# Retimed norm, rank, step-size and state turns of the trunk's tick schedule, with reordered ScalarE work and initial scan loads

A Trainium2 kernel in raw Bass, reviewed for correctness before it was run.

## The reference

~~~python
import numpy as np
import jax
import jax.numpy as jnp
def _softmax(x, axis=-1):
    return jax.nn.softmax(x, axis=axis)
def _gelu(x):
    return jax.nn.gelu(x, approximate=True)
def _silu(x):
    return jax.nn.silu(x)
def _sigmoid(x):
    return jax.nn.sigmoid(x)
def _layernorm(x, axis=-1, eps=1e-05):
    m = jnp.mean(x, axis=axis, keepdims=True)
    v = jnp.var(x, axis=axis, keepdims=True)
    return (x - m) / jnp.sqrt(v + eps)
def _scatter_add(tgt, idx, src, axis=0):
    return tgt.at[idx].add(src)
def _segment_sum(src, seg, n):
    return jax.ops.segment_sum(src, seg, n)
kernel_name = 'mk_seq_postln_d2_jaxref_r4_021953'
def setup_inputs(seed: int=0):
    np.random.seed(seed)
    _w = jnp.asarray
    def _L0_attn_setup():
        import jax, jax.numpy as jnp
        import numpy as np
        EPS = 1e-05
        CHUNK = 128
        def lightning_attn(q, k, v, ld, chunk=CHUNK):
            b, n, h, d = q.shape
            nc = n // chunk
            idx = jnp.arange(chunk)
            diff = idx[:, None] - idx[None, :]
            mask = diff >= 0
            D = jnp.exp(ld[:, None, None] * jnp.where(mask, diff, 0)) * mask
            q_decay = jnp.exp(ld[None, :] * (idx + 1)[:, None])
            k_decay = jnp.exp(ld[None, :] * (chunk - 1 - idx)[:, None])
            chunk_decay = jnp.exp(ld * chunk)
            qc = jnp.moveaxis(q.reshape(b, nc, chunk, h, d), 1, 0)
            kc = jnp.moveaxis(k.reshape(b, nc, chunk, h, d), 1, 0)
            vc = jnp.moveaxis(v.reshape(b, nc, chunk, h, d), 1, 0)
            def step(S, inp):
                qb, kb, vb = inp
                scores = jnp.einsum('bchd,bshd->bhcs', qb, kb) * D[None]
                o_intra = jnp.einsum('bhcs,bshd->bchd', scores, vb)
                o_inter = jnp.einsum('bchd,bhde->bche', qb, S) * q_decay[None, :, :, None]
                S_new = chunk_decay[None, :, None, None] * S + jnp.einsum('bshd,bshe->bhde', kb * k_decay[None, :, :, None], vb)
                return (S_new, o_intra + o_inter)
            S0 = jnp.zeros((b, h, d, d), dtype=q.dtype)
            S_final, oc = jax.lax.scan(step, S0, (qc, kc, vc))
            out = jnp.moveaxis(oc, 0, 1).reshape(b, n, h, d)
            return (out, S_final)
        def group_rmsnorm_fused_gate(o, gate, w, num_heads):
            b, n, d = o.shape
            hd = d // num_heads
            o = o * jax.nn.sigmoid(gate)
            og = o.reshape(b, n, num_heads, hd)
            og = og * jax.lax.rsqrt(jnp.mean(og * og, axis=-1, keepdims=True) + EPS)
            return og.reshape(b, n, d) * w
        key = jax.random.key(seed)
        ks = jax.random.split(key, 10)
        B, N, D, H = (2, 1024, 512, 16)
        HD = D // H
        s = 1.0 / np.sqrt(D)
        x = jax.random.normal(ks[0], (B, N, D), dtype=jnp.float32)
        log_decay = -jax.random.uniform(ks[1], (H,), dtype=jnp.float32, minval=0.01, maxval=1.0)
        Wq = jax.random.normal(ks[2], (D, D), dtype=jnp.float32) * s
        Wk = jax.random.normal(ks[3], (D, D), dtype=jnp.float32) * s
        Wv = jax.random.normal(ks[4], (D, D), dtype=jnp.float32) * s
        Wo = jax.random.normal(ks[5], (D, D), dtype=jnp.float32) * s
        Wg1 = jax.random.normal(ks[6], (D, HD), dtype=jnp.float32) * s
        Wg2 = jax.random.normal(ks[7], (HD, D), dtype=jnp.float32) / np.sqrt(HD)
        norm_w = jnp.ones((D,), dtype=jnp.float32)
        return {'x': x, 'log_decay': log_decay, 'Wq': Wq, 'Wk': Wk, 'Wv': Wv, 'Wo': Wo, 'Wg1': Wg1, 'Wg2': Wg2, 'norm_w': norm_w}
    _L0_attn_in = _L0_attn_setup()
    def _L0_ffn_setup():
        import jax, jax.numpy as jnp
        import numpy as np
        B, S, D, H = (4, 512, 512, 2048)
        def fwht(x):
            orig_shape = x.shape
            n = orig_shape[-1]
            x = x.reshape(-1, n)
            h = 1
            while h < n:
                xb = x.reshape(-1, n // (2 * h), 2, h)
                a = xb[:, :, 0, :]
                b = xb[:, :, 1, :]
                x = jnp.stack([a + b, a - b], axis=2).reshape(-1, n)
                h *= 2
            scale = jnp.asarray(1.0 / np.sqrt(n), dtype=x.dtype)
            return (x * scale).reshape(orig_shape)
        key = jax.random.key(seed)
        kx, k1, k2, k3 = jax.random.split(key, 4)
        x = jax.random.normal(kx, (B, S, D), dtype=jnp.float32)
        W1 = jax.random.normal(k1, (H, D), dtype=jnp.float32) * (1.0 / np.sqrt(D))
        W2 = jax.random.normal(k2, (D, H), dtype=jnp.float32) * (1.0 / np.sqrt(H))
        W3 = jax.random.normal(k3, (H, D), dtype=jnp.float32) * (1.0 / np.sqrt(D))
        return {'x': x, 'W1': W1, 'W2': W2, 'W3': W3}
    _L0_ffn_in = _L0_ffn_setup()
    def _L1_attn_setup():
        import jax, jax.numpy as jnp
        import numpy as np
        DIM = 512
        DT_RANK = 64
        DIM_INNER = 512
        D_STATE = 32
        B_SZ = 4
        L = 512
        def _selective_scan(u, delta, A, Bm, Cm, D_param):
            def step(h, inp):
                delta_t, B_t, C_t, u_t = inp
                dA = jnp.exp(delta_t[:, :, None] * A[None])
                dBu = (delta_t * u_t)[:, :, None] * B_t[:, None, :]
                h = dA * h + dBu
                y_t = jnp.einsum('bdn,bn->bd', h, C_t)
                return (h, y_t)
            b = u.shape[0]
            h0 = jnp.zeros((b, A.shape[0], A.shape[1]), dtype=u.dtype)
            xs = (jnp.moveaxis(delta, 1, 0), jnp.moveaxis(Bm, 1, 0), jnp.moveaxis(Cm, 1, 0), jnp.moveaxis(u, 1, 0))
            _, ys = jax.lax.scan(step, h0, xs)
            y = jnp.moveaxis(ys, 0, 1)
            return y + u * D_param[None, None, :]
        key = jax.random.key(seed)
        ks = jax.random.split(key, 6)
        x = jax.random.normal(ks[0], (B_SZ, L, DIM), dtype=jnp.float32)
        z = jax.random.normal(ks[1], (B_SZ, L, DIM_INNER), dtype=jnp.float32)
        W_bc = jax.random.normal(ks[2], (DT_RANK + 2 * D_STATE, DIM), dtype=jnp.float32) * DIM ** (-0.5)
        W_dt = jax.random.normal(ks[3], (DIM_INNER, DT_RANK), dtype=jnp.float32) * DT_RANK ** (-0.5)
        b_dt = jax.random.normal(ks[4], (DIM_INNER,), dtype=jnp.float32) * 0.1
        A_log = jnp.log(jnp.tile(jnp.arange(1, D_STATE + 1, dtype=jnp.float32), (DIM_INNER, 1)))
        D_param = jnp.ones((DIM_INNER,), dtype=jnp.float32)
        return {'x': x, 'z': z, 'W_bc': W_bc, 'W_dt': W_dt, 'b_dt': b_dt, 'A_log': A_log, 'D_param': D_param}
    _L1_attn_in = _L1_attn_setup()
    def _L1_ffn_setup():
        import jax, jax.numpy as jnp
        import numpy as np
        HIDDEN = 512
        INTER = 2048
        BATCH, LOCAL_SEQ = (2, 1024)
        key = jax.random.key(seed)
        k1, k2, k3 = jax.random.split(key, 3)
        h_shard = jax.random.normal(k1, (BATCH, LOCAL_SEQ, HIDDEN), dtype=jnp.float32)
        w_gate_up = jax.random.normal(k2, (2 * INTER, HIDDEN), dtype=jnp.float32) * 0.02
        w_down = jax.random.normal(k3, (HIDDEN, INTER), dtype=jnp.float32) * 0.02
        return {'h_shard': h_shard, 'w_gate_up': w_gate_up, 'w_down': w_down}
    _L1_ffn_in = _L1_ffn_setup()
    _d = {'L0_attn_x': _L0_attn_in['x'], 'L0_attn_log_decay': _L0_attn_in['log_decay'], 'L0_attn_Wq': _L0_attn_in['Wq'], 'L0_attn_Wk': _L0_attn_in['Wk'], 'L0_attn_Wv': _L0_attn_in['Wv'], 'L0_attn_Wo': _L0_attn_in['Wo'], 'L0_attn_Wg1': _L0_attn_in['Wg1'], 'L0_attn_Wg2': _L0_attn_in['Wg2'], 'L0_attn_norm_w': _L0_attn_in['norm_w'], 'L0_ffn_W1': _L0_ffn_in['W1'], 'L0_ffn_W2': _L0_ffn_in['W2'], 'L0_ffn_W3': _L0_ffn_in['W3'], 'L1_attn_z': _L1_attn_in['z'], 'L1_attn_W_bc': _L1_attn_in['W_bc'], 'L1_attn_W_dt': _L1_attn_in['W_dt'], 'L1_attn_b_dt': _L1_attn_in['b_dt'], 'L1_attn_A_log': _L1_attn_in['A_log'], 'L1_attn_D_param': _L1_attn_in['D_param'], 'L1_ffn_w_gate_up': _L1_ffn_in['w_gate_up'], 'L1_ffn_w_down': _L1_ffn_in['w_down']}
    _x0 = _d['L0_attn_x']
    _d['L0_attn_x'] = jax.random.normal(jax.random.fold_in(jax.random.key(seed), 1), (2, 1024, 512), dtype=_x0.dtype)
    del _x0
    return _d
def reference(L0_attn_x, L0_attn_log_decay, L0_attn_Wq, L0_attn_Wk, L0_attn_Wv, L0_attn_Wo, L0_attn_Wg1, L0_attn_Wg2, L0_attn_norm_w, L0_ffn_W1, L0_ffn_W2, L0_ffn_W3, L1_attn_z, L1_attn_W_bc, L1_attn_W_dt, L1_attn_b_dt, L1_attn_A_log, L1_attn_D_param, L1_ffn_w_gate_up, L1_ffn_w_down):
    def _L0_attn_ref(x, log_decay, Wq, Wk, Wv, Wo, Wg1, Wg2, norm_w):
        import jax, jax.numpy as jnp
        import numpy as np
        EPS = 1e-05
        CHUNK = 128
        def lightning_attn(q, k, v, ld, chunk=CHUNK):
            b, n, h, d = q.shape
            nc = n // chunk
            idx = jnp.arange(chunk)
            diff = idx[:, None] - idx[None, :]
            mask = diff >= 0
            D = jnp.exp(ld[:, None, None] * jnp.where(mask, diff, 0)) * mask
            q_decay = jnp.exp(ld[None, :] * (idx + 1)[:, None])
            k_decay = jnp.exp(ld[None, :] * (chunk - 1 - idx)[:, None])
            chunk_decay = jnp.exp(ld * chunk)
            qc = jnp.moveaxis(q.reshape(b, nc, chunk, h, d), 1, 0)
            kc = jnp.moveaxis(k.reshape(b, nc, chunk, h, d), 1, 0)
            vc = jnp.moveaxis(v.reshape(b, nc, chunk, h, d), 1, 0)
            def step(S, inp):
                qb, kb, vb = inp
                scores = jnp.einsum('bchd,bshd->bhcs', qb, kb) * D[None]
                o_intra = jnp.einsum('bhcs,bshd->bchd', scores, vb)
                o_inter = jnp.einsum('bchd,bhde->bche', qb, S) * q_decay[None, :, :, None]
                S_new = chunk_decay[None, :, None, None] * S + jnp.einsum('bshd,bshe->bhde', kb * k_decay[None, :, :, None], vb)
                return (S_new, o_intra + o_inter)
            S0 = jnp.zeros((b, h, d, d), dtype=q.dtype)
            S_final, oc = jax.lax.scan(step, S0, (qc, kc, vc))
            out = jnp.moveaxis(oc, 0, 1).reshape(b, n, h, d)
            return (out, S_final)
        def group_rmsnorm_fused_gate(o, gate, w, num_heads):
            b, n, d = o.shape
            hd = d // num_heads
            o = o * jax.nn.sigmoid(gate)
            og = o.reshape(b, n, num_heads, hd)
            og = og * jax.lax.rsqrt(jnp.mean(og * og, axis=-1, keepdims=True) + EPS)
            return og.reshape(b, n, d) * w
        b, n, d = x.shape
        H = log_decay.shape[0]
        hd = d // H
        q = jax.nn.silu(jnp.einsum('bnd,de->bne', x, Wq).reshape(b, n, H, hd))
        k = jax.nn.silu(jnp.einsum('bnd,de->bne', x, Wk).reshape(b, n, H, hd))
        v = jax.nn.silu(jnp.einsum('bnd,de->bne', x, Wv).reshape(b, n, H, hd))
        o, _ = lightning_attn(q, k, v, log_decay)
        o = o.reshape(b, n, d)
        gate = jnp.einsum('bnk,kd->bnd', jnp.einsum('bnd,dk->bnk', x, Wg1), Wg2)
        o = group_rmsnorm_fused_gate(o, gate, norm_w, H)
        return jnp.einsum('bnd,de->bne', o, Wo)
    def _L0_ffn_ref(x, W1, W2, W3):
        import jax, jax.numpy as jnp
        import numpy as np
        B, S, D, H = (4, 512, 512, 2048)
        def fwht(x):
            orig_shape = x.shape
            n = orig_shape[-1]
            x = x.reshape(-1, n)
            h = 1
            while h < n:
                xb = x.reshape(-1, n // (2 * h), 2, h)
                a = xb[:, :, 0, :]
                b = xb[:, :, 1, :]
                x = jnp.stack([a + b, a - b], axis=2).reshape(-1, n)
                h *= 2
            scale = jnp.asarray(1.0 / np.sqrt(n), dtype=x.dtype)
            return (x * scale).reshape(orig_shape)
        up_gate = jnp.einsum('bsd,hd->bsh', x, W1)
        up_lin = jnp.einsum('bsd,hd->bsh', x, W3)
        hidden = jax.nn.silu(up_gate) * up_lin
        hidden = fwht(hidden)
        out = jnp.einsum('bsh,dh->bsd', hidden, W2)
        return out
    def _L1_attn_ref(x, z, W_bc, W_dt, b_dt, A_log, D_param):
        import jax, jax.numpy as jnp
        import numpy as np
        DIM = 512
        DT_RANK = 64
        DIM_INNER = 512
        D_STATE = 32
        B_SZ = 4
        L = 512
        def _selective_scan(u, delta, A, Bm, Cm, D_param):
            def step(h, inp):
                delta_t, B_t, C_t, u_t = inp
                dA = jnp.exp(delta_t[:, :, None] * A[None])
                dBu = (delta_t * u_t)[:, :, None] * B_t[:, None, :]
                h = dA * h + dBu
                y_t = jnp.einsum('bdn,bn->bd', h, C_t)
                return (h, y_t)
            b = u.shape[0]
            h0 = jnp.zeros((b, A.shape[0], A.shape[1]), dtype=u.dtype)
            xs = (jnp.moveaxis(delta, 1, 0), jnp.moveaxis(Bm, 1, 0), jnp.moveaxis(Cm, 1, 0), jnp.moveaxis(u, 1, 0))
            _, ys = jax.lax.scan(step, h0, xs)
            y = jnp.moveaxis(ys, 0, 1)
            return y + u * D_param[None, None, :]
        A = -jnp.exp(A_log)
        deltaBC = jnp.einsum('bld,od->blo', x, W_bc)
        dt_r = deltaBC[..., :DT_RANK]
        Bm = deltaBC[..., DT_RANK:DT_RANK + D_STATE]
        Cm = deltaBC[..., DT_RANK + D_STATE:]
        dt = jnp.einsum('blr,dr->bld', dt_r, W_dt)
        delta = jax.nn.softplus(dt + b_dt[None, None, :])
        y = _selective_scan(x, delta, A, Bm, Cm, D_param)
        return y
    def _L1_ffn_ref(h_shard, w_gate_up, w_down):
        import jax, jax.numpy as jnp
        import numpy as np
        HIDDEN = 512
        INTER = 2048
        BATCH, LOCAL_SEQ = (2, 1024)
        batch, local_seq, hidden = h_shard.shape
        gate_up = jnp.einsum('bsh,oh->bso', h_shard, w_gate_up)
        gate, up = jnp.split(gate_up, 2, axis=-1)
        h = jax.nn.silu(gate) * up
        out = jnp.einsum('bsi,hi->bsh', h, w_down)
        return out
    x = L0_attn_x
    x = _layernorm(x + _L0_attn_ref(x, L0_attn_log_decay, L0_attn_Wq, L0_attn_Wk, L0_attn_Wv, L0_attn_Wo, L0_attn_Wg1, L0_attn_Wg2, L0_attn_norm_w), axis=-1)
    x = _layernorm(x + _L0_ffn_ref(x, L0_ffn_W1, L0_ffn_W2, L0_ffn_W3), axis=-1)
    x = _layernorm(x + _L1_attn_ref(x, L1_attn_z, L1_attn_W_bc, L1_attn_W_dt, L1_attn_b_dt, L1_attn_A_log, L1_attn_D_param), axis=-1)
    x = _layernorm(x + _L1_ffn_ref(x, L1_ffn_w_gate_up, L1_ffn_w_down), axis=-1)
    return x
_drawn_inputs = setup_inputs
def setup_inputs(seed=0):
    import zlib
    import numpy as np
    out = dict(_drawn_inputs(seed))
    spreads = {'L0_attn_norm_w': (1.0, 0.2), 'L1_attn_D_param': (1.0, 0.2)}
    factors = {}
    for name, (base, spread) in spreads.items():
        noise = np.random.default_rng([zlib.crc32(name.encode()), seed]).standard_normal(out[name].shape)
        drawn = base * np.exp(spread * noise) if base else spread * noise
        out[name] = jnp.asarray(drawn.astype(out[name].dtype))
    for name, factor in factors.items():
        out[name] = (out[name] * factor).astype(out[name].dtype)
    return out
~~~

## The kernel before

This version passed the check below.

Parts that the change does not touch are left out, as marked.

~~~python
from contextlib import ExitStack
import concourse.bass as bass
from concourse import mybir
F32 = mybir.dt.float32
F32R = mybir.dt.float32r
BF16 = mybir.dt.bfloat16
I32 = mybir.dt.int32
ALU = mybir.AluOpType
ACT = mybir.ActivationFunctionType
P = 128
D = 512
KD = D // P
BATCH, SEQ = 2, 1024
TOK = BATCH * SEQ
TT = 512
NT = TOK // TT
TILES_PER_SEQ = SEQ // TT
HID = 2048
NH, HD = 16, 32
HPT = P // HD
CH = 128
CPT = TT // CH
NS = 32
RK = 64
EPS = 1e-5
EXP_TANH = "exp_and_others"
LOG_EXP = "natural_log_exp_and_others"
HC = 4
NC = HID // P
UNITS = NC // HC
SW = 64
NSL = D // SW
E_DIFF, E_POS, E_MASK, E_REV = (i * P for i in range(4))
EW = E_REV + 1
C_ID, C_HEAD, C_HAD, C_SUM = (i * P for i in range(4))
C_EPS = 4 * P
CW = C_EPS + 1
SLOTS = 3
class Prog:
    def __init__(self, nc, ctx):
        self.nc, self.ctx = nc, ctx
    def sb(self, name, shape, dt=F32):
        return self.ctx.enter_context(self.nc.sbuf_tensor(name, shape, dt))
    def ps(self, name, shape, dt=F32):
        return self.ctx.enter_context(self.nc.psum_tensor(name, shape, dt))
    def sem(self, name):
        return self.nc.alloc_semaphore(name)
# ... lines 48 to 76 left out
def attention_phase(nc, joint, w13a, en, cn, w13b, w13x, x_dram, aw_d, ld_tok, ld_feat, ld_cols, wg1_d, wg2_d, nw_d, w2n, w2h):
    with ExitStack() as ctx:
# ... lines 79 to 141 left out
        FIRST = (["q"] * KD + ["had0"] * 2 + ["k"] * KD + ["v"] * CPT + ["gate"] * KD + ["had1"] * 2
                 + ["kT"] * CPT)
        SECOND = (["q"] * KD + ["had0"] * 2 + ["norm"] * KD + ["k"] * KD + ["v"] * CPT + ["gate"] * KD
                  + ["had1"] * 2 + ["kT"] * CPT + ["wo"] * KD)
        NEXT = (["mp"] + ["q"] * 2 + ["mb"] + ["q"] * 2 + ["had0"] * 2 + ["vp"] + ["norm"] * KD + ["vb"] + ["k"] * KD
                + ["v"] * CPT + ["gate"] * KD + ["had1"] * 2 + ["kT"] * CPT + ["wo"] * KD)
        TAIL = ["norm"] * KD + ["wo"] * KD
        PER_ROUND = [FIRST, SECOND] + [NEXT] * (NT - 2) + [TAIL]
        ITEMS = sum(PER_ROUND, [])
        STAGES = NC.bit_length() - 1
        BF = 2 * STAGES
# ... lines 153 to 171 left out
        ROUNDS = [Round(t) for t in range(NT + 1)]
        BLOCKS = 2 * NC
# ... lines 174 to 181 left out
        with nc.Block() as block:
# ... lines 183 to 429 left out
            def _(act):
# ... lines 431 to 576 left out
                HEADS = [(j, m) for j in range(HPT) for m in range(KD)]
# ... lines 578 to 712 left out
                    dve.wait_ge(s_st, (CPT + 1) * t + 1)
                    for c in range(CPT):
                        n = CPT * t + c
                        for j in range(HPT):
                            dve.wait_ge(s_sc, HPT * n + j + 1)
                            dve.tensor_tensor(pr[:, j], scores[j], dmask[:, j], ALU.mult).then_inc(s_pr, 1)
                        dve.wait_ge(s_u, n + 1)
                        for m in range(KD):
                            mm = dve.scalar_tensor_tensor(out=st[:, m], in0=st[:, m], scalar=cdec[:, m:m + 1],
                                                          in1=u_ps[:, m], op0=ALU.mult, op1=ALU.add)
                        mm.then_inc(s_st, 1)
                        dve.wait_ge(s_o, n + 1)
                        gated = sig[:, :, c * CH:(c + 1) * CH]
                        dve.scalar_tensor_tensor(out=gated, in0=gated, scalar=1.0, in1=o_ps[:, :, :],
                                                 op0=ALU.add, op1=ALU.mult).then_inc(s_og, 1)
                        dve.wait_ge(s_st, n + t + 2)
                for rd in ROUNDS:
                    body(rd)
QD = P // NS
QB = 32 // QD
JB = P // 32
SPO = JB * QB
NO = NT * KD
STEPS = NO * SPO
BY_POOL = JB - 1
NO_STEP = -10 ** 6
PIECES = 6 * HC
PER_PASS = UNITS * PIECES
CHUNKS = 2 * NT * NC
LAST_UNIT = 2 * NT * UNITS - 1
FIRST_TICK = -24
SCAN_TICK, SCAN_SPAN = 118, 536
LAST_TICK = 2 * NT * PER_PASS + 24
ALONE = (UNITS, LAST_UNIT + 1)
DOWN_PIECES = [(m, part) for m in range(KD) for part in range(HC // 2)]
PIECE_AT, GATE_END, UP_END, DOWN_END = {}, {}, {}, {}
def put(tick, kind, unit, which):
    PIECE_AT[tick] = kind, unit, which
    if kind == "down":
        if which[1] == HC // 2 - 1:
            DOWN_END[unit, which[0]] = tick
    elif which % 4 == 1:
        GATE_END[HC * unit + which // 4] = tick
    elif which % 4 == 3:
        UP_END[HC * unit + which // 4] = tick
for u_ in range(LAST_UNIT + 2):
    t_ = PIECES * u_
    if u_ in ALONE:
        down_at_ = list(range(2 * KD))
        order_ = sorted(DOWN_PIECES, key=lambda d: d[1])
    else:
        down_at_ = [4 * m + 2 + part for m, part in DOWN_PIECES]
        order_ = DOWN_PIECES
    if u_:
        for pos_, d_ in zip(down_at_, order_):
            put(t_ + pos_, "down", u_ - 1, d_)
    if u_ <= LAST_UNIT:
        for i_, pos_ in enumerate(pos for pos in range(PIECES) if pos not in down_at_):
            put(t_ + pos_, "gate_up", u_, i_)
ADD_TICK = {key: tick + (key[0] + 1 not in ALONE) for key, tick in DOWN_END.items()}
ADD_AT = {tick: key for key, tick in ADD_TICK.items()}
NORM_TILE = (2, 3, 0, 1, 0, 2, 3, 1, 0, 2, 1, 3, 2, 3)
NORM_SCRATCH = (1, 1, 0, 1, 1, 0, 1, 1, 0, 0, 1, 1, 0, 0)
PASSES_BEFORE_NORM = (0, 0, 1, 2, 2, 3, 4, 4, 5, 5, 6, 6, 7, 7)
NORM_WIDE = (2, 2, 2, 2, 1, 2, 2, 1, 1, 1, 1, 2, 2, 2)
NORM_BEFORE_FFN = (None, None, 0, 1, 4, 7, 9, 11)
NORM_AFTER_SCAN = NORM_BEFORE_FFN[NT:]
NORM_BEFORE_SCAN = (2, 3, 5, 6)
NORM_AT_END = (8, 10, 12, 13)
AT_ONCE = (NORM_BEFORE_SCAN[0], NORM_AT_END[-1])
ZERO_MEAN = NORM_BEFORE_SCAN + NORM_AT_END
WITH_MEAN = [e for e in range(len(NORM_TILE)) if e not in ZERO_MEAN]
PASS_BEFORE = {e: p for es, first in ((NORM_BEFORE_SCAN, 0), (NORM_AT_END, NT)) for p, e in enumerate(es, first)}
MEAN_PARTS_TICK = {0: 8, 1: 41, 4: 269, 7: 449, 9: 537, 11: 660}
MEAN_TICK = {0: 11, 1: 43, 4: 273, 7: 453, 9: 541, 11: 660}
VAR_PARTS_TICK = (19, 48, 105, 210, 281, 306, 402, 461, 498, 549, 594, 663, 690, 777)
VAR_TICK = (22, 53, 105, 212, 283, 308, 404, 465, 500, 551, 596, 663, 692, 777)
SPLIT_TICK = (FIRST_TICK, 84, 163, 282, 374, 469, 556, 665)
RANK_TICK = (106, 215, 312, 408)
DT_TICK = ((107, 109, 111, 112), (216, 221, 225, 229), (317, 321, 325, 329), (413, 417, 421, 425))
STATES_TICK = ((113, 114), (233, 235), (330, 332), (426, 428))
SOFT_TICK = ((108, (0,)), (114, (1, 2, 3)))
LOG_TICK = (None, 230, 331, 427)
PARTS_TICK = ((109, 123, 132, 141), (231, 240, 249, 258), (332, 342, 352, 362), (428, 436, 443, 450))
PARTS_STEPS = (0, 1, 2, 1, 3, 4, 5, 7)
PARTS_STEPS_FIRST = (0, 0, 0, 0, 0, 0, 0, 1)
PRE_TICK = (34, 58, 66, 74, 82) + tuple(126 + 22 * i for i in range(NC - 5))
def at_tick(ticks):
    return {tick: i for i, tick in enumerate(ticks)}
def at_tick_by_m(ticks, step=None):
    return {tick + (0 if step is None else (PARTS_STEPS if t or m else PARTS_STEPS_FIRST)[step]): (t, m)
            for t, row in enumerate(ticks) for m, tick in enumerate(row)}
def stretch(start, width):
    return [start + k // width for k in range(KD)]
MEAN_PARTS_AT = {tick: e for e, tick in MEAN_PARTS_TICK.items()}
MEAN_AT = {tick: e for e, tick in MEAN_TICK.items()}
VAR_PARTS_AT, VAR_AT = at_tick(VAR_PARTS_TICK), at_tick(VAR_TICK)
CENTRE_AT, SQUARE_AT, SCALE_AT, FIRST_SQUARE = {}, {}, {}, {}
for e_, w_ in enumerate(NORM_WIDE):
    if e_ in ZERO_MEAN:
        squares_ = [ADD_TICK[PASS_BEFORE[e_] * UNITS + UNITS - 1, k] + 1 for k in range(KD)]
    else:
        squares_ = stretch(MEAN_TICK[e_] + 3 - w_ + (w_ == 1), w_)
        for k_, tick_ in enumerate(stretch(MEAN_TICK[e_] + 1, w_)):
            CENTRE_AT.setdefault(tick_, []).append((e_, k_))
    FIRST_SQUARE[e_] = squares_[0]
    for k_, tick_ in enumerate(squares_):
        SQUARE_AT.setdefault(tick_, []).append((e_, k_))
    for k_, tick_ in enumerate([VAR_TICK[e_]] * KD if e_ in AT_ONCE else stretch(VAR_TICK[e_] + 1, w_)):
        SCALE_AT.setdefault(tick_, []).append((e_, k_))
SCALE_TICK_END = {e: VAR_TICK[e] if e in AT_ONCE else VAR_TICK[e] + 1 + (KD - 1) // w for e, w in enumerate(NORM_WIDE)}
SPLIT_AT = {b_ + k_: (p_, k_) for p_, b_ in enumerate(SPLIT_TICK) if p_ for k_ in range(KD)}
RANK_AT = at_tick(RANK_TICK)
RANK_COPY_AT = {tick + (t > 0): t for t, tick in enumerate(RANK_TICK)}
DT_AT = at_tick_by_m(DT_TICK)
STATES_AT = at_tick_by_m(STATES_TICK)
SIZE_AT, INPUT_AT, HIGH_AT, DELTA_STORE_AT, REST_AT, MID_AT, LOW_AT, PARTS_STORE_AT = (
    at_tick_by_m(PARTS_TICK, step) for step in range(8))
SOFT_AT = {tick: (0, ms) for tick, ms in SOFT_TICK}
EXP_AT = {tick if t_ or ms == (0,) else DT_TICK[0][KD - 1]: (t_, ms) for tick, (t_, ms) in SOFT_AT.items()}
EXP_AT.update({tick + 1: (t_, (m_,)) for tick, (t_, m_) in DT_AT.items() if t_})
LOG_AT = {LOG_TICK[t_] + min(m_, 2): (t_, (2, 3) if m_ == 2 else (m_,)) for t_ in range(1, NT) for m_ in range(KD - 1)}
NORM_IN_SCAN = [e for e, tick in enumerate(VAR_TICK) if SCAN_TICK <= tick < SCAN_TICK + SCAN_SPAN - 1]
LOG_TABLE_AT = [VAR_TICK[e] for e in NORM_IN_SCAN] + [tick for tick in LOG_TICK if tick]
TANH_TABLE_AT = [VAR_TICK[e] + 1 for e in NORM_IN_SCAN] + [tick + 3 for tick in LOG_TICK if tick]
PRE_AT = at_tick(PRE_TICK)
TANH_AT, HIDDEN_AT, H_SPLIT_AT = ({tick + n: idx for idx, tick in ends.items()}
                                  for ends, n in ((GATE_END, 1), (UP_END, 1), (UP_END, 2)))
W13_HIGH_AT = {UP_END[idx - 2] + 1: idx for idx in range(2, NC)}
RAW13_AT = {tick + 2: idx + 2 for tick, idx in W13_HIGH_AT.items() if idx + 2 < NC}
W2_HIGH_AT = {PIECES * u + tick: HC * u + c for u in range(UNITS) for c, tick in enumerate((1, 4, 9, 12) if u else (3, 9, 13, 18))}
RAW2_AT = {tick + 2: idx + 2 for tick, idx in W2_HIGH_AT.items() if idx + 2 < NC}
W13_STORE_AT = {tick + 3: idx for tick, idx in W13_HIGH_AT.items()}
W13_LOAD_AT = {}
W2_LOAD_AT = {}
for idx_ in range(NC, CHUNKS):
    for branch_, ends_ in enumerate((GATE_END, UP_END)):
        W13_LOAD_AT.setdefault(ends_[idx_ - 2] + 1, []).append((idx_, branch_))
for u_ in range(UNITS, LAST_UNIT + 1):
    for m_ in range(KD):
        W2_LOAD_AT.setdefault(DOWN_END[u_ - 1 - (u_ == UNITS), m_] + 1, []).append((u_, m_))
PARTS_BEFORE_NORM = [sum(low < FIRST_SQUARE[e] for low in LOW_AT) for e in range(len(NORM_TILE))]
def bank_of(name, key):
    if name == "down":
        return key[1] if key[0] + 1 in ALONE else 0
    return 3 if name in ("mean_parts", "mean", "var_parts", "var") and key == NORM_AFTER_SCAN[-1] else 0
TURN, TURNS = {}, [0, 0, 0, 0]
for tick_ in range(FIRST_TICK, LAST_TICK):
    for name_, at_ in (("mean_parts", MEAN_PARTS_AT), ("mean", MEAN_AT), ("var_parts", VAR_PARTS_AT), ("var", VAR_AT), ("rank", RANK_AT), ("states", STATES_AT), ("dt", DT_AT)):
        if tick_ in at_:
            b_ = bank_of(name_, at_[tick_])
            TURN[name_, at_[tick_]] = TURNS[b_]
            TURNS[b_] += 1
    if tick_ in ADD_AT:
# ... lines 867 to 869 left out
def step_at(tick):
    n = tick - SCAN_TICK
    if n < 0:
        return n
# ... lines 874 to 899 left out
def trunk_phase(nc, joint, w13a, w2a, w13x, w2b, sel_d, ysel_d, bsel_d, wall_d, wdt_d, fp_d, al_d, out):
    w2x = nc.dram_tensor("w2_split", (2, UNITS, KD, P, HC, 2, P), F32, kind="Internal").ap()
    parts_d = nc.dram_tensor("delta_x_parts", (NO, P, 3, TT), BF16, kind="Internal").ap()
    delta_d = nc.dram_tensor("delta", (NO, QB * QD, JB, TT), F32, kind="Internal").ap()
    ND, NU, NB, NH, NC_, NR, LAG = 2, 2, 2, 6, 7, 6, 4
    W13, RH = 2, 6
    with ExitStack() as ctx:
# ... lines 907 to 986 left out
        with nc.Block() as block:
            @block.sync
            def _(sp):
# ... lines 990 to 1020 left out
                    sp.dma_start(w13[idx % W13][:, branch].bitcast(F32), w13x[layer, c, branch])\
                      .then_inc(s_in13[branch][idx % W13], 16)
                def w2_load(unit, m):
                    layer = unit // UNITS // NT
                    sp.wait_ge(s_y, KD * (unit - 1 - (unit == UNITS)) + m + 1)
                    if unit < 2 * UNITS:
                        sp.wait_ge(s_st2[unit - UNITS], 16 * HC)
                    if unit == UNITS:
                        sp.wait_ge(s_st2[UNITS - 2], 16 * HC)
                    if layer:
                        sp.wait_ge(s_bs, 16 * NC)
                    sp.dma_start(w2[:, m].bitcast(F32), w2x[layer, unit % UNITS, m]).then_inc(s_in2[m], 16)
                def pre_load(c):
                    if c:
                        sp.wait_ge(s_bo, c)
                    sp.dma_start(pre[:, 0], w2b[:, c]).then_inc(s_bl, 16)
                def pre_store(c):
                    sp.wait_ge(s_bo, c + 1)
                    sp.dma_start(w2x[1, c // HC, :, :, c % HC].rearrange("m p s t -> p m (s t)"),
                                 pre_hl.rearrange("p m s t -> p m (s t)")).then_inc(s_bs, 16)
                def delta_store(t, m):
                    n = KD * t + m
                    sp.wait_ge(s_de, n + 1)
                    sp.dma_start(delta_d[n].rearrange("d j t -> j d t"), delta_of(t)[:, m]).then_inc(s_ds, 16)
                def parts_store(t, m):
                    n = KD * t + m
                    sp.wait_ge(s_p3, n + 1)
                    sp.dma_start(parts_d[n], parts[:, :, :]).then_inc(s_wr, 16)
                    sp.wait_ge(s_ds, 16 * (n + 1))
                def stack_load(o):
                    sp.wait_ge(s_wr, 16 * (o + 1))
                    if o >= 2:
                        sp.wait_ge(s_uu, SPO * (o - 1) + 1)
                    for i in range(3):
                        sp.dma_start(stk[i * 32:(i + 1) * 32, o % 2],
                                     parts_d[o, :, i].rearrange("(j d) t -> d j t", j=JB)).then_inc(s_ld[o % 2], 16)
                def delta_load(pair):
                    s = 2 * pair
                    o, r, j = place(s)
                    if s >= NR:
                        sp.wait_ge(s_da, s - NR + 2)
                    rows = delta_d[o, r * QD:(r + 1) * QD, j:j + 2].rearrange("d j t -> d (j t)")
                    sp.dma_start(dring[:, s % NR:s % NR + 2].rearrange("p j t -> p (j t)"),
                                 rows.unsqueeze(0).to_broadcast([NS, QD, 2 * TT])).then_inc(s_dr[pair % (NR // 2)], 16)
                def tile_out(e):
                    t = NORM_TILE[e]
                    for k in range(KD):
                        sp.wait_ge(s_x, KD * e + k + 1)
                        sp.dma_start(out[:, k, tok(t)], x[:, k, tok(t)]).then_inc(s_out, 16)
                constants()
                for tick in range(FIRST_TICK, LAST_TICK):
                    s = step_at(tick)
                    if s >= 0 and s % 2 == 0 and s + NR < STEPS:
                        delta_load((s + NR) // 2)
                    if tick in RAW13_AT:
                        raw13_load(RAW13_AT[tick])
                    if tick in W13_STORE_AT:
                        w13_store(W13_STORE_AT[tick])
                    if tick in RAW2_AT:
                        raw2_load(RAW2_AT[tick])
                    if tick - 3 in W2_HIGH_AT:
                        w2_store(W2_HIGH_AT[tick - 3])
                    for idx, branch in W13_LOAD_AT.get(tick, ()):
                        w13_load(idx, branch)
                    for unit, m in W2_LOAD_AT.get(tick, ()):
                        w2_load(unit, m)
                    if tick - 9 in PRE_AT:
                        pre_store(PRE_AT[tick - 9])
                    if tick in PRE_AT:
                        pre_load(PRE_AT[tick])
                    if tick in PARTS_STORE_AT:
                        parts_store(*PARTS_STORE_AT[tick])
                        if PARTS_STORE_AT[tick] == (0, 0):
                            stack_load(0)
                            for pair in range(NR // 2):
                                delta_load(pair)
                    if tick in DELTA_STORE_AT:
                        delta_store(*DELTA_STORE_AT[tick])
                    o, step = divmod(s, SPO)
                    if s >= 0 and step == 20 and o + 1 < NO:
                        stack_load(o + 1)
                    for e in NORM_AT_END:
                        if tick == SCALE_TICK_END[e]:
                            tile_out(e)
                sp.wait_ge(s_out, 16 * NT * KD)
            @block.tensor
            def _(pe):
                def gate_up(unit, i, half):
                    c, branch, k = i // 4, i // 2 % 2, i % 2 * 2 + half
                    idx = HC * unit + c
                    f = unit // UNITS
                    slot = f % 2
                    if i % 2 == 0 and half == 0:
                        if idx < NC:
                            pe.wait_ge(s_lo13, idx + 1)
                        else:
                            pe.wait_ge(s_in13[branch][idx % W13], 16 * ((idx - NC) // W13 + 1))
                    if unit % UNITS == 0 and c == 0 and branch == 0:
                        pe.wait_ge(s_xl, KD * f + k + 1)
                    if k == 0 and idx:
                        if branch == 0:
                            pe.wait_ge(s_sg, idx)
                        else:
                            pe.wait_ge(s_h, idx)
                    ks = slice(k * P, (k + 1) * P)
                    mm = three_passes(pe, (gate, up)[branch][:, :], w13[idx % W13][:, branch, 0, ks],
                                      w13[idx % W13][:, branch, 1, ks], xh[:, slot, k], xl[:, slot, k], k == 0, k == KD - 1)
                    if k == KD - 1:
                        mm.then_inc((s_g, s_u)[branch], 1)
                def down(unit, m, c):
                    idx = HC * unit + c
                    if c == 0:
                        if unit == LAST_UNIT:
                            pe.wait_ge(s_hs, STEPS)
                        pe.wait_ge(s_bank[bank_of("down", (unit, m))], TURN["down", (unit, m)])
                        if unit >= UNITS:
                            pe.wait_ge(s_in2[m], 16 * (unit - UNITS + 1))
                    if m == 0:
                        pe.wait_ge(s_hl, idx + 1)
                        if unit < UNITS:
                            pe.wait_ge(s_lo2, idx + 1)
                    mm = three_passes(pe, bank_for("down", (unit, m)), w2_of(unit)[:, m, c, 0], w2_of(unit)[:, m, c, 1],
                                      hh[:, idx % RH], hl[:, idx % RH], c == 0, c == HC - 1)
                    if c == HC - 1:
                        mm.then_inc(s_y, 1)
                def ffn(tick, half):
                    if tick in PIECE_AT and tick > UP_END[0]:
                        kind, unit, which = PIECE_AT[tick]
                        if kind == "down":
                            down(unit, which[0], 2 * which[1] + half)
                        else:
                            gate_up(unit, which, half)
                def mean_parts(e):
                    t = NORM_TILE[e]
                    pe.wait_ge(s_bank[bank_of("mean_parts", e)], TURN["mean_parts", e])
                    if e == 0:
                        pe.wait_ge(s_cm, 2)
                    if e in NORM_AFTER_SCAN:
                        pe.wait_ge(s_yo, KD * (t + 1))
                    for k in range(KD):
                        mm = pe.matmul(bank_for("mean_parts", e)[k * HD:(k + 1) * HD, :], ones[:, 0:HD], x[:, k, tok(t)],
                                       tile_position=(0, k * HD))
                    mm.then_inc(s_mp, 1)
                def mean_of(e):
                    pe.wait_ge(s_bank[bank_of("mean", e)], TURN["mean", e])
                    pe.matmul(bank_for("mean", e), ones[:, 0:P], mean[:, :]).then_inc(s_m, 1)
                def var_parts(e):
                    pe.wait_ge(s_bank[bank_of("var_parts", e)], TURN["var_parts", e])
                    for k in range(KD):
                        pe.wait_ge(s_q, KD * e + k + 1)
                        mm = pe.matmul(bank_for("var_parts", e)[k * HD:(k + 1) * HD, :], ones[:, 0:HD], squares_of(e)[:, k],
                                       tile_position=(0, k * HD))
                    mm.then_inc(s_vp, 1)
# ... lines 1174 to 1192 left out
                def bank_turn(tick, half):
                    if tick in MEAN_PARTS_AT and half == 0:
                        mean_parts(MEAN_PARTS_AT[tick])
                    if tick in MEAN_AT and half == (tick in MEAN_PARTS_AT):
                        mean_of(MEAN_AT[tick])
                    if tick in VAR_PARTS_AT and half == 0:
                        var_parts(VAR_PARTS_AT[tick])
                    if tick in VAR_AT and half == (tick in VAR_PARTS_AT):
                        var_of(VAR_AT[tick])
                    if tick in RANK_AT:
# ... lines 1203 to 1254 left out
            def _(act):
# ... lines 1256 to 1302 left out
                def mean_copy(e):
                    act.wait_ge(s_m, WITH_MEAN.index(e) + 1)
                    act.copy(mean[:, :], bank_for("mean", e)).then_inc(s_bank[bank_of("mean", e)], 1)
                def var_parts(e):
                    act.wait_ge(s_vp, e + 1)
                    if e:
                        act.wait_ge(s_x, KD * e)
                    act.mul(rstd[:, :], bank_for("var_parts", e), HD / D).then_inc(s_bank[bank_of("var_parts", e)], 1)
                def inverse_root(e):
                    if e not in AT_ONCE and e not in NORM_IN_SCAN:
# ... lines 1313 to 1340 left out
                def rank_copy(t):
                    act.wait_ge(s_rm, t + 1)
                    act.copy(rbc[:, :], bank[:, :]).then_inc(s_bank[0], 1)
                def states_copy(t, i):
                    act.wait_ge(s_bc, 2 * t + i + 1)
                    if t >= 2:
                        act.wait_ge(s_hc, KD * SPO * (t - 1))
                    act.copy((brep, crep)[i][:, t % 2], bank[:, :]).then_inc(s_bank[0], 1)
                def dt_take(t, m):
                    act.wait_ge(s_dt, KD * t + m + 1)
                    if m == 0:
                        act.wait_ge(s_u, NC * (t + 1))
                    act.activation(soft_of(t)[:, m], bank[:, :], ACT.Abs, bias=bdt[:, m:m + 1]).then_inc(s_ab, 1)
                    act.activation(delta_of(t)[:, m], bank[:, :], ACT.Relu, bias=bdt[:, m:m + 1]).then_inc(s_bank[0], 1)
                def soft_exp(t, ms):
                    n, part = KD * t + ms[-1] + 1, soft_of(t)[:, ms[0]:ms[-1] + 1]
                    act.wait_ge(s_ab, n)
                    act.activation(part, part, ACT.Exp, scale=-1.0).then_inc(s_ex, len(ms))
                def soft_log(t, ms):
                    n, part = KD * t + ms[-1] + 1, soft_of(t)[:, ms[0]:ms[-1] + 1]
                    act.preload_act_table_set(LOG_EXP)
                    act.wait_ge(s_ex, n)
                    act.activation(part, part, ACT.Ln, bias=1.0).then_inc(s_so, len(ms))
                    act.preload_act_table_set(EXP_TANH)
                def log_only(t, ms):
                    n, part = KD * t + ms[-1] + 1, soft_of(t)[:, ms[0]:ms[-1] + 1]
                    act.wait_ge(s_ex, n)
                    act.activation(part, part, ACT.Ln, bias=1.0).then_inc(s_so, len(ms))
                def part_high(t, m):
                    n = KD * t + m
                    act.wait_ge(s_du, n + 1)
                    if n:
                        act.wait_ge(s_wr, 16 * n)
                    act.copy(parts[:, 0], soft_of(t)[:, m]).then_inc(s_p0, 1)
                def part_mid(t, m):
                    act.wait_ge(s_p1, KD * t + m + 1)
                    act.copy(parts[:, 1], soft_of(t)[:, m]).then_inc(s_p2, 1)
                def decay(s):
                    pair = s // 2
                    if s % 2 == 0:
                        act.wait_ge(s_dr[pair % (NR // 2)], 16 * (pair // (NR // 2) + 1))
                    if s >= ND:
                        act.wait_ge(s_hs, s - ND + 1)
                    act.activation(da[:, s % ND], dring[:, s % NR], ACT.Exp,
                                   scale=a[:, column(s):column(s) + 1]).then_inc(s_da, 1)
                def copy_input(quad):
                    i = spread_turn(JB * quad + BY_POOL)
                    act.wait_ge(s_uu, i + 1)
                    if quad >= 2:
                        act.wait_ge(s_dp, quad - 1)
                    act.copy(us[:, quad % 2], uu[:, input_bank(JB * quad + BY_POOL)]).then_inc(s_us, 1)
                def carry(s):
                    act.wait_ge(s_hs, s + 2)
                    act.copy(last[:, column(s):column(s) + 2], hs[:, s % NH:s % NH + 2, TT - 1]).then_inc(s_ca, 1)
                for tick in range(FIRST_TICK, LAST_TICK):
                    s = step_at(tick)
                    if tick in LOG_TABLE_AT:
                        act.preload_act_table_set(LOG_EXP)
                    if tick in TANH_TABLE_AT:
                        act.preload_act_table_set(EXP_TANH)
                    if tick in W13_HIGH_AT:
                        w13_high(W13_HIGH_AT[tick])
                    if s == -1:
                        copy_input(0)
                        copy_input(1)
                    if 0 <= s + 1 < STEPS:
                        decay(s + 1)
                    if s == -1:
                        states_copy(0, 1)
                    if tick in MEAN_PARTS_AT:
                        mean_parts(MEAN_PARTS_AT[tick])
                    if tick in MEAN_AT:
                        mean_copy(MEAN_AT[tick])
                    if tick in VAR_PARTS_AT:
                        var_parts(VAR_PARTS_AT[tick])
                    if tick in VAR_AT:
                        inverse_root(VAR_AT[tick])
                    if tick in RANK_COPY_AT:
                        rank_copy(RANK_COPY_AT[tick])
                    if tick in STATES_AT and STATES_AT[tick] != (0, 1):
                        states_copy(*STATES_AT[tick])
                    if tick == PARTS_TICK[0][0]:
                        part_high(0, 0)
                    if tick in DT_AT:
                        dt_take(*DT_AT[tick])
                    if tick == PARTS_TICK[0][0]:
                        part_mid(0, 0)
                    if tick in TANH_AT and TANH_AT[tick]:
                        tanh(TANH_AT[tick])
                    if tick in H_SPLIT_AT:
                        h_high(H_SPLIT_AT[tick])
                    if 0 <= s < STEPS and s % JB == 1 and s // JB + 2 < STEPS // JB:
                        copy_input(s // JB + 2)
                    if s >= 4 and s % 2 == 0 and s - 4 < STEPS and keeps(s - 4):
                        carry(s - 4)
                    for e, k in SQUARE_AT.get(tick, ()):
                        square(e, k)
                    if tick in SPLIT_AT:
                        x_high(*SPLIT_AT[tick])
                    if tick == 9:
                        a_neg()
                    if tick in W2_HIGH_AT:
                        w2_high(W2_HIGH_AT[tick])
                    if tick in EXP_AT:
                        soft_exp(*EXP_AT[tick])
                    if tick in SOFT_AT:
                        soft_log(*SOFT_AT[tick])
                    if tick in LOG_AT:
                        log_only(*LOG_AT[tick])
                    if tick in HIGH_AT and tick > PARTS_TICK[0][0]:
                        part_high(*HIGH_AT[tick])
                    if tick in MID_AT and tick > PARTS_TICK[0][0]:
                        part_mid(*MID_AT[tick])
                    if tick - 5 in PRE_AT:
                        pre_centre(PRE_AT[tick - 5])
                    if tick - 6 in PRE_AT:
                        pre_high(PRE_AT[tick - 6])
            @block.vector
            def _(dve):
                def silu(idx):
                    dve.wait_ge(s_th, idx + 1)
                    dve.scalar_tensor_tensor(out=sg[:, idx % RH], in0=sg[:, idx % RH], scalar=1.0, in1=gate[:, :],
                                             op0=ALU.add, op1=ALU.mult).then_inc(s_sg, 1)
                def hidden(idx):
                    dve.wait_ge(s_sg, idx + 1)
                    dve.wait_ge(s_u, idx + 1)
                    dve.scalar_tensor_tensor(out=sg[:, idx % RH], in0=sg[:, idx % RH], scalar=0.5, in1=up[:, :],
                                             op0=ALU.mult, op1=ALU.mult).then_inc(s_h, 1)
                def add(unit, m):
                    xt = x[:, m, tok(layer_tile(unit)[1])]
                    dve.wait_ge(s_y, KD * unit + m + 1)
                    dve.tensor_tensor(xt, xt, bank_for("down", (unit, m)), ALU.add)\
                       .then_inc(s_bank[bank_of("down", (unit, m))], 1)
                def centre(e, k):
                    xt = x[:, k, tok(NORM_TILE[e])]
                    if k == 0:
                        dve.wait_ge(*taken("mean", e))
                    dve.tensor_tensor(xt, xt, mean[:, :], ALU.subtract).then_inc(s_c, 1)
                def scale(e, k):
                    xt = x[:, k, tok(NORM_TILE[e])]
                    if k == 0:
                        dve.wait_ge(s_r, e + 1)
                    dve.tensor_tensor(xt, xt, rstd[:, :], ALU.mult).then_inc(s_x, 1)
                def step_size(t, m):
                    dve.wait_ge(s_so, KD * t + m + 1)
                    dve.wait_ge(*taken("dt", (t, m)))
                    dve.tensor_tensor(delta_of(t)[:, m], delta_of(t)[:, m], soft_of(t)[:, m], ALU.add).then_inc(s_de, 1)
                def step_input(t, m):
                    dve.wait_ge(s_de, KD * t + m + 1)
                    dve.tensor_tensor(soft_of(t)[:, m], delta_of(t)[:, m], x[:, m, tok(t)], ALU.mult).then_inc(s_du, 1)
                def inject_pair(quad):
                    s = JB * quad
                    if s % (KD * SPO) == 0:
                        dve.wait_ge(*taken("states", (s // (KD * SPO), 0)))
                    dve.wait_ge(s_uu, spread_turn(s + 1) + 1)
                    if quad:
                        dve.wait_ge(s_hs, s - 1)
                    dve.tensor_tensor(db[:, :, :], uu[:, :, :],
                                      brep[:, tile_of(s // SPO) % 2].unsqueeze(1).to_broadcast([P, 2, TT]),
                                      ALU.mult).then_inc(s_db, 1)
                def inject_third(quad):
                    s = JB * quad + 2
                    dve.wait_ge(s_uu, spread_turn(s) + 1)
                    dve.wait_ge(s_hs, s - 1)
                    dve.tensor_tensor(db[:, 0], uu[:, input_bank(s)], brep[:, tile_of(s // SPO) % 2],
                                      ALU.mult).then_inc(s_db, 1)
                def scan(s):
                    dve.wait_ge(s_da, s + 1)
                    if s % JB == BY_POOL:
# ... lines 1510 to 1638 left out
def program(nc, x_d, en, cn, w2n, aw, ld_tok, ld_feat, ld_cols, wg1_d, wg2_d, nw_d, w13a, sel_d, ysel_d, bsel_d,
            wall_d, wdt_d, fp_d, al_d, w13b, w2b, out):
    w13x = nc.dram_tensor("w13_split", (2, NC, 2, P, 2, KD * P), F32, kind="Internal").ap()
    w2h = nc.dram_tensor("w2_hadamard", (P, HID // P, D), F32, kind="Internal").ap()
# ... lines 1643 to 1647 left out
def kernel(**inputs):
# ... lines 1649 to 1686 left out
    arrays = {
# ... lines 1688 to 1697 left out
        "wg2": np.tile(n["L0_attn_Wg2"], (KD, 1)),
# ... lines 1699 to 1711 left out
    args = [nc.dram_tensor(f"in_{k}", a.shape, mybir.dt.from_np(a.dtype), kind="ExternalInput").ap()
            for k, a in arrays.items()]
    out = nc.dram_tensor("out_t", (P, KD, TOK), F32, kind="ExternalOutput").ap()
# ... lines 1715 to 1719 left out
~~~

## The change

The change tunes the static tick schedule of the trunk phase so that ScalarE and the shared PSUM bank hold up the selective scan less. Some mean, variance, rank and dt turns move to earlier free ticks, and the state turns of the last two tiles move three ticks later, still behind their dt turns. From the start of the scan, ScalarE's evacuation of the variance partial sums comes after the tick's tanh, hidden split, input copy and carry, which feed other engines. The first delta loads are issued ahead of the first stack load, so that the first decays can start sooner.

~~~diff
--- before.py
+++ after.py
@@ -782,16 +782,16 @@
 AT_ONCE = (NORM_BEFORE_SCAN[0], NORM_AT_END[-1])
 ZERO_MEAN = NORM_BEFORE_SCAN + NORM_AT_END
 WITH_MEAN = [e for e in range(len(NORM_TILE)) if e not in ZERO_MEAN]
 PASS_BEFORE = {e: p for es, first in ((NORM_BEFORE_SCAN, 0), (NORM_AT_END, NT)) for p, e in enumerate(es, first)}
-MEAN_PARTS_TICK = {0: 8, 1: 41, 4: 269, 7: 449, 9: 537, 11: 660}
+MEAN_PARTS_TICK = {0: 8, 1: 41, 4: 269, 7: 445, 9: 533, 11: 660}
 MEAN_TICK = {0: 11, 1: 43, 4: 273, 7: 453, 9: 541, 11: 660}
-VAR_PARTS_TICK = (19, 48, 105, 210, 281, 306, 402, 461, 498, 549, 594, 663, 690, 777)
-VAR_TICK = (22, 53, 105, 212, 283, 308, 404, 465, 500, 551, 596, 663, 692, 777)
+VAR_PARTS_TICK = (16, 48, 105, 210, 281, 306, 402, 461, 498, 549, 594, 663, 690, 777)
+VAR_TICK = (19, 53, 105, 212, 283, 308, 404, 465, 500, 551, 596, 663, 692, 777)
 SPLIT_TICK = (FIRST_TICK, 84, 163, 282, 374, 469, 556, 665)
-RANK_TICK = (106, 215, 312, 408)
-DT_TICK = ((107, 109, 111, 112), (216, 221, 225, 229), (317, 321, 325, 329), (413, 417, 421, 425))
-STATES_TICK = ((113, 114), (233, 235), (330, 332), (426, 428))
+RANK_TICK = (106, 215, 311, 407)
+DT_TICK = ((107, 109, 111, 112), (216, 217, 221, 229), (313, 317, 325, 331), (409, 413, 421, 427))
+STATES_TICK = ((113, 114), (233, 235), (333, 335), (429, 431))
 SOFT_TICK = ((108, (0,)), (114, (1, 2, 3)))
 LOG_TICK = (None, 230, 331, 427)
 PARTS_TICK = ((109, 123, 132, 141), (231, 240, 249, 258), (332, 342, 352, 362), (428, 436, 443, 450))
 PARTS_STEPS = (0, 1, 2, 1, 3, 4, 5, 7)
@@ -1090,11 +1090,11 @@
                         pre_load(PRE_AT[tick])
                     if tick in PARTS_STORE_AT:
                         parts_store(*PARTS_STORE_AT[tick])
                         if PARTS_STORE_AT[tick] == (0, 0):
-                            stack_load(0)
                             for pair in range(NR // 2):
                                 delta_load(pair)
+                            stack_load(0)
                     if tick in DELTA_STORE_AT:
                         delta_store(*DELTA_STORE_AT[tick])
                     o, step = divmod(s, SPO)
                     if s >= 0 and step == 20 and o + 1 < NO:
@@ -1410,9 +1410,9 @@
                     if tick in MEAN_PARTS_AT:
                         mean_parts(MEAN_PARTS_AT[tick])
                     if tick in MEAN_AT:
                         mean_copy(MEAN_AT[tick])
-                    if tick in VAR_PARTS_AT:
+                    if tick in VAR_PARTS_AT and tick < SCAN_TICK:
                         var_parts(VAR_PARTS_AT[tick])
                     if tick in VAR_AT:
                         inverse_root(VAR_AT[tick])
                     if tick in RANK_COPY_AT:
@@ -1432,8 +1432,10 @@
                     if 0 <= s < STEPS and s % JB == 1 and s // JB + 2 < STEPS // JB:
                         copy_input(s // JB + 2)
                     if s >= 4 and s % 2 == 0 and s - 4 < STEPS and keeps(s - 4):
                         carry(s - 4)
+                    if tick in VAR_PARTS_AT and tick >= SCAN_TICK:
+                        var_parts(VAR_PARTS_AT[tick])
                     for e, k in SQUARE_AT.get(tick, ()):
                         square(e, k)
                     if tick in SPLIT_AT:
                         x_high(*SPLIT_AT[tick])
~~~

## The check

The check is the build for the chip, then a run in the instruction-level simulator with its race detector on. The run must end, and the outputs must be finite and agree with the reference within bounds. The ways it can end:

A. it passes
B. a data race: two accesses to the same memory (SBUF, PSUM or DRAM) that nothing orders, a PSUM bank conflict among them
C. a semaphore race: a wait that different increments can meet, or an increment or clear that is not ordered with a wait and can change what the wait sees
D. deadlock or hang: instructions wait on each other for ever, whether the build finds the cycle, the simulator stops, or the run times out
E. NaN or inf turns up in an output or on the way
F. wrong values: finite, but they differ from the reference by more than the check allows
G. a read of memory that was never written or still holds another tile's data, or an access out of bounds
H. the build refuses the kernel: no space, an operand or instruction that the hardware rules do not allow, or a check of the builder such as low-precision accumulation
I. the chip stops the program with an error

## The review, before the run

**Bank 0 slots.** A normal unit's downs start at offsets 2, 6, 10 and 14 of its 24 ticks. Each add is numbered two ticks later, after any turn of that tick. Offsets 3-4, 7-8, 11-12 and 15-16 are therefore closed to other turns, and 2, 6, 10 and 14 to a turn that PE issues in half 1.
- Mean parts 445 and 533 fall on offsets 13 and 5.
- Ranks 311 and 407 both fall on 23.
- dt 217 and 221 fall on 1 and 5. dt 313/317/325/331 and 409/413/421/427 fall on 1, 5, 13 and 19.
- States 333/335 and 429/431 fall on 21 and 23.
- Ticks 16 and 19 lie in unit 0, which has no downs.

All are free. `TURN` is recomputed from the same tables, so PE order and the `s_bank` counts agree.

**Producers of the moved turns.**
- Norm 5 scales at 309-310 and norm 6 at 405-406, before ranks 311 and 407.
- `rank_copy` follows at 312 and 408, before dt 313 and 409. `TURN["dt", (t, 0)]` covers its increment.
- `act.wait_ge(s_u, NC * (t + 1))` needs passes ending at ticks 288 and 384, both earlier.
- The exps of dt 331 and 427 run at 332 and 428. The logs of m = 2, 3 run at 333 and 429. Safe.
- Norm 0's squares at 12-13 precede variance parts at 16; its scale moves to 20-21.
- Mean parts 9 at 533 waits for `s_yo`; at an even scan rate that tick is about step 396, past the tile's end at 384. Part of this mapping is not shown.

**Scratch reuse.** `FIRST_SQUARE`, `LOW_AT` and `SPLIT_TICK` are unchanged. `var_parts` on ScalarE still waits for `s_vp` and `s_x` before it writes `rstd`.

**Initial loads.** `parts_store(0, 0)` ends with a wait on `s_ds`, so `delta_load` reads stored data. `stack_load(0)` keeps its own `s_wr` wait. Safe in either order.

**ScalarE order inside a tick: the least trusted place.** Variance parts used to precede `inverse_root` for every norm. Now the first call is limited to `tick < SCAN_TICK`. The second, `if tick in VAR_PARTS_AT and tick >= SCAN_TICK`, stands after `carry`, well below `if tick in VAR_AT: inverse_root(VAR_AT[tick])`.

This is harmless where the two ticks differ (210/212, 281/283, …, 690/692). Three norms put both on one tick: norm 2 at 105, norm 11 at 663 and norm 13 at 777. Tick 105 is below 118 and keeps the old order. Ticks 663 and 777 are above it, although the scan span ends at 654, so there `inverse_root(e)` is issued before `var_parts(e)` of the same norm.

Norm 11 in numbers:
- It uses bank 3. The turns there are down (3, 3) = 0, mean parts = 1, mean = 2, var parts = 3, var = 4.
- On PE, `half == (tick in VAR_PARTS_AT)` puts `var_parts(11)` in half 0 and `var_of(11)` in half 1. `var_of`, whose body is not shown, must wait like `mean_of` for `s_bank[3] >= 4`, since it reads the `rstd` that ScalarE writes.
- The fourth increment is the `then_inc` on `act.mul(rstd[:, :], bank_for("var_parts", e), HD / D)` in ScalarE's `var_parts(11)`.
- ScalarE reaches `inverse_root(11)` first. Its wait is also not shown, but it consumes the result of `var_of(11)`, so it must wait for PE's completion.

ScalarE waits for PE's variance matmul. PE waits at `s_bank[3]` = 3 for an increment that sits behind ScalarE's own wait. ScalarE's queue is strict FIFO, as the Trainium skill's PSUM page states, so `var_parts(11)` cannot overtake. VectorE then stalls on `s_r` in `scale(11, 0)`, and the last FFN pass and the outputs never complete. Tick 777 would repeat the cycle.

No unsynchronised access is visible before tick 663, so a race report first is unlikely. Only an `inverse_root` without a wait on PE could avoid the cycle, and that would have been a race before the change.

Chances: A 4%, B 1%, C 1%, D 91%, E 0.5%, F 1%, G 0.5%, H 0.5%, I 0.5%.

Forecast: D.

## The result

The version deadlocked.

~~~text
DeadlockException: Deadlock detected!
simulate(): machine quiescent with 37 timeline(s) still parked — deadlock:
  core 0 I-11909: parked on DeviceAcquire { device: Engine { engine: PE, component: WAIT_STAGE }, role: OTHER, parts: DeviceParts { mask: 65535, mode: 0 } }
  core 0 I-11909: parked on SemWait { wait: SyncWait { sync_type: semaphore, id: 190, ant_name: Some("bank_taken3"), wait_mode: sem_ge_imm, wait_value: Some(4), wait_reg: None }, receive_overhead_ns: 29 }
  core 0 I-11910: parked on DeviceAcquire { device: Engine { engine: PE, component: WAIT_STAGE }, role: OTHER, parts: DeviceParts { mask: 65535, mode: 0 } }
  core 0 I-11911: parked on DeviceAcquire { device: Engine { engine: PE, component: WAIT_STAGE }, role: OTHER, parts: DeviceParts { mask: 65535, mode: 0 } }
  core 0 I-11912: parked on DeviceAcquire { device: Engine { engine: PE, component: WAIT_STAGE }, role: OTHER, parts: DeviceParts { mask: 65535, mode: 0 } }
  core 0 I-11914: parked on DeviceAcquire { device: Engine { engine: PE, component: WAIT_STAGE }, role: OTHER, parts: DeviceParts { mask: 65535, mode: 0 } }
  core 0 I-16022: parked on SemWait { wait: SyncWait { sync_type: semaphore, id: 216, ant_name: Some("norm_var"), wait_mode: sem_ge_imm, wait_value: Some(12), wait_reg: None }, receive_overhead_ns: 8 }
  core 0 I-16024: parked on DeviceAcquire { device: Engine { engine: Activation, component: WAIT_STAGE }, role: OTHER, parts: DeviceParts { mask: 65535, mode: 0 } }
  core 0 I-16025: parked on DeviceAcquire { device: Engine { engine: Activation, component: WAIT_STAGE }, role: OTHER, parts: DeviceParts { mask: 65535, mode: 0 } }
  core 0 I-16027: parked on DeviceAcquire { device: Engine { engine: Activation, component: WAIT_STAGE }, role: OTHER, parts: DeviceParts { mask: 65535, mode: 0 } }
  core 0 I-16029: parked on DeviceAcquire { device: Engine { engine: Activation, component: WAIT_STAGE }, role: OTHER, parts: DeviceParts { mask: 65535, mode: 0 } }
  core 0 I-20462: parked on SemWait { wait: SyncWait { sync_type: semaphore, id: 186, ant_name: Some("y_done"), wait_mode: sem_ge_imm, wait_value: Some(108), wait_reg: None }, receive_overhead_ns: 7 }
  core 0 I-20464: parked on DeviceAcquire { device: Engine { engine: DVE, component: WAIT_STAGE }, role: OTHER, parts: DeviceParts { mask: 65535, mode: 0 } }
  core 0 I-20465: parked on DeviceAcquire { device: Engine { engine: DVE, component: WAIT_STAGE }, role: OTHER, parts: DeviceParts { mask: 65535, mode: 0 } }
[cut]
~~~

## The repair

A later version passed the same check. Against the failing version:

~~~diff
--- before.py
+++ after.py
@@ -1405,19 +1405,19 @@
                         copy_input(1)
                     if 0 <= s + 1 < STEPS:
                         decay(s + 1)
                     if s == -1:
                         states_copy(0, 1)
                     if tick in MEAN_PARTS_AT:
                         mean_parts(MEAN_PARTS_AT[tick])
                     if tick in MEAN_AT:
                         mean_copy(MEAN_AT[tick])
-                    if tick in VAR_PARTS_AT and tick < SCAN_TICK:
+                    if tick in VAR_PARTS_AT and not 0 <= s < STEPS:
                         var_parts(VAR_PARTS_AT[tick])
                     if tick in VAR_AT:
                         inverse_root(VAR_AT[tick])
                     if tick in RANK_COPY_AT:
                         rank_copy(RANK_COPY_AT[tick])
                     if tick in STATES_AT and STATES_AT[tick] != (0, 1):
                         states_copy(*STATES_AT[tick])
                     if tick == PARTS_TICK[0][0]:
                         part_high(0, 0)
@@ -1427,19 +1427,19 @@
                         part_mid(0, 0)
                     if tick in TANH_AT and TANH_AT[tick]:
                         tanh(TANH_AT[tick])
                     if tick in H_SPLIT_AT:
                         h_high(H_SPLIT_AT[tick])
                     if 0 <= s < STEPS and s % JB == 1 and s // JB + 2 < STEPS // JB:
                         copy_input(s // JB + 2)
                     if s >= 4 and s % 2 == 0 and s - 4 < STEPS and keeps(s - 4):
                         carry(s - 4)
-                    if tick in VAR_PARTS_AT and tick >= SCAN_TICK:
+                    if tick in VAR_PARTS_AT and 0 <= s < STEPS:
                         var_parts(VAR_PARTS_AT[tick])
                     for e, k in SQUARE_AT.get(tick, ()):
                         square(e, k)
                     if tick in SPLIT_AT:
                         x_high(*SPLIT_AT[tick])
                     if tick == 9:
                         a_neg()
                     if tick in W2_HIGH_AT:
                         w2_high(W2_HIGH_AT[tick])
~~~

## Which parts matter

Each of these was run through the same check:

- only the part of the repair at lines 1414 to 1414 (from `if tick in VAR_PARTS_AT and tick < SCAN_TICK:`) of the failing version: failed with a data race ("RaceCondition: Single-core race (core 0) / WRITE(rstd) without proper synchronization with prior op WRITE(rstd) which is Activation instruction #1268, but this WRITE is only synchronized with Activation instructions through #1267. / Prior Instruction I-15306 : ACT Activation wait:S[norm_x]>=32 out=[dt.float32@rstd_set:[[512, 128], [1, 512]]] in=[dt.float32@y_or_aux_set:[[512, 128], [1, 512]], 0, 0.0625, 0] func=ActivationFunctionType.Identity  update:S[bank_taken0]++1")
- only the part of the repair at lines 1436 to 1436 (from `if tick in VAR_PARTS_AT and tick >= SCAN_TICK:`) of the failing version: deadlocked, as before

## Why

The fault is the split of ScalarE's `var_parts` call. The first call became `if tick in VAR_PARTS_AT and tick < SCAN_TICK:`. The second, `if tick in VAR_PARTS_AT and tick >= SCAN_TICK:`, stands after `carry`, below `inverse_root(VAR_AT[tick])`. Where a norm has both on one tick from 118 on, its two ScalarE halves change places. That holds for norm 11 (663/663) and norm 13 (777/777).

Norm 11 gives the message. Its turns on bank 3 are down (3, 3) = 0, mean parts = 1, mean = 2, variance parts = 3, variance = 4.

- **PE, tick 663, in code order:** half 0 issues `var_parts(11)`, which needs count 3. Half 1 issues `var_of(11)`, which needs count 4.
- **ScalarE, tick 663, in code order:** `inverse_root(11)` comes first. Its `var_parts(11)`, with `.then_inc(s_bank[bank_of("var_parts", e)], 1)`, comes later.

PE's `var_of(11)` is the waiter on "bank_taken3" with `wait_value: Some(4)`. The holder of that increment is ScalarE's `var_parts(11)`, queued behind `inverse_root(11)`. That instruction is the waiter on "norm_var" with `wait_value: Some(12)`, which is 11 + 1, and its holder is PE's `var_of(11)`. The body of `var_of`, and that of `inverse_root` after its first line, are left out. PE's variance parts are already past when PE waits for 4, so the missing "norm_var" must be the later signal.

The third wait is a consequence. "y_done" at 108 is 4·26 + 3 + 1, the wait of `add(26, 3)`. The last piece of down (26, 3) lies on tick 663, and PE has not got past `var_of(11)`.

The repair replaces both conditions by another pair of complements: `not 0 <= s < STEPS` for the early place and `0 <= s < STEPS` for the late one. Ticks 663 and 777 lie after the scan, so their variance parts precede `inverse_root` again. Norms inside the scan have the two on different ticks (210/212 to 594/596), so the late place is harmless there. This restores the order and is a cure, not a silencing.

Both lines are needed, as the part runs show:

- **Line 1414 alone** makes the conditions overlap, so a norm after the scan is issued twice. The race names an earlier one. Its prior write waits `S[norm_x]>=32`, which is KD·8, with factor 0.0625 = HD / D, so it is `var_parts(8)`, due at tick 498. The failing version passed norm 8 cleanly. The likely reading is that tick 498 carries no scan step (536 ticks for 512 steps, and `NO_STEP` exists), so norm 8 is issued twice with nothing that orders the two writes of `rstd`. The rest of `step_at` is left out, so this is inferred.
- **Line 1436 alone** leaves a gap: norms 11, 12 and 13 meet neither condition, and by the same reading nor does norm 8. Their increment is never issued. That run deadlocked too; the place where it stopped is not printed.

The moved ticks and the swap of `stack_load(0)` with `delta_load` stay in the version that passed, so they have nothing to do with the failure. That norm 13 would hang likewise is not run, since the machine stops at norm 11.

## On a chip

Yes, a chip would hang as well: each engine waits on a semaphore whose increment lies behind the other's wait, and neither increment can overtake. This rests on the code order and on the Trainium skill's page "PSUM — Partial Sum Buffer", by which ScalarE's queue is strict FIFO and matmuls start and complete in program order; no chip run is shown.

## The review in hindsight

The review was right. The deciding step was to compare `VAR_PARTS_TICK` with `VAR_TICK` norm by norm, find the three equal pairs (105, 663, 777), and test each against `SCAN_TICK`. It then counted bank 3's turns and predicted the wait for 4 that the tool printed.

One detail was wrong: "VectorE then stalls on `s_r` in `scale(11, 0)`". VectorE was parked on "y_done" at 108, the wait of `add(26, 3)`. That could be suspected from the tables: the last piece of down (26, 3) falls on tick 663, where PE is stuck, so its add at tick 664 cannot run either. VectorE's order within tick 664 is left out, so which of the two comes first was not visible. The forecast does not depend on it.

## What to carry to other kernels

When a call moves to another place in a per-tick loop body, list every item whose producer and consumer share one tick, and check that the producer still comes first on that engine. A guard such as "from the start of a phase" also takes in everything after the phase, so test the items beyond its end. When one call that has to be issued once per item is split over two places, the two conditions must be exact complements over the items, which the failing pair also was, so check the order as well: the part runs here gave a race with the early condition repaired alone and a deadlock with the late one repaired alone.
